# A change to a kernel

A Trainium2 kernel in raw Bass. Each change is traced through the code before it is run; then its result is given, and at the end why.

## The inputs

From the reference program:

~~~python
kernel_name = 'mk_sandwich_d2_jaxref_r8_f634f7'
~~~

The reference program's inputs, by name, type and shape:

~~~text
L0_attn_x: float32 [2, 512, 256]
L0_attn_rms_w: float32 [256]
L0_attn_wq: float32 [256, 256]
L0_attn_bq: float32 [256]
L0_attn_wk: float32 [256, 256]
L0_attn_bk: float32 [256]
L0_attn_wv: float32 [256, 256]
L0_attn_bv: float32 [256]
L0_attn_wo: float32 [256, 256]
L0_attn_bo: float32 [256]
L0_ffn_router_w: float32 [8, 256]
L0_ffn_down_w: float32 [8, 16, 256]
L0_ffn_up_w: float32 [8, 256, 16]
L1_attn_wq: float32 [256, 256]
L1_attn_wk: float32 [256, 256]
L1_attn_wv: float32 [256, 256]
L1_attn_wo: float32 [256, 256]
L1_attn_lq1: float32 [32]
L1_attn_lk1: float32 [32]
L1_attn_lq2: float32 [32]
L1_attn_lk2: float32 [32]
L1_ffn_router_w: float32 [256, 64]
L1_ffn_router_bias: float32 [64]
L1_ffn_wg: float32 [64, 256, 64]
L1_ffn_wu: float32 [64, 256, 64]
L1_ffn_wd: float32 [64, 64, 256]
L1_ffn_swg: float32 [2, 256, 256]
L1_ffn_swu: float32 [2, 256, 256]
L1_ffn_swd: float32 [2, 256, 256]
~~~

## The kernel

This version passes the check below. Parts that the changes do not touch are left out, as marked.

~~~python
from contextlib import ExitStack
import numpy as np
import concourse.bass as bass
from concourse import mybir
P = 128
B, S, D = 2, 512, 256
TOK = B * S
NT = TOK // P
TB = S // P
KT = D // P
HEADS0, HD0 = 16, 16
ROT = HD0 // 2
# ... lines 13 to 20 left out
LAMBDA_INIT = 0.2
NEG = -1.0e30
SLOT = (32, 64)
GROUPS = (4, 8)
CHUNKS = ((0,), (1, 3), (2,))
OFF = {0: 0, 1: 0, 3: S - P, 2: 0}
WIDTH = tuple(max(OFF[j] + S - P * j for j in tiles) for tiles in CHUNKS)
NCH = len(CHUNKS)
QSTEPS = 2 * NCH
QUADS = MAPS // 4
PSLOTS = 4
STEPS = QUADS * QSTEPS
WEIGH_AT = (5, 7, 8)
# ... lines 34 to 57 stand in the diff
TILE_AT = ((0, 1, 2, 3), (0, 6, 7, 8))
NORM_AT, MORE_AT, PARTS_AT, LOW_AT, TURNED_AT, STORE_AT = (1, 1), (1, 2), (2, 2), (2, 3), (2, 5), (3, 5)
OUT1, LN5, ADD5, NORM6, TURN3, ROUTE, ROUTED_EXP = 0, 3, 8, 14, 15, 16, 19
AFTER1 = ROUTED_EXP + 1
def apart(b, i):
    return b == 1 and i < 1
BESIDE01 = {step: (LN1, ADD1) if step == LN1 else (step,) for step in range(PREP) if step <= LAST_STEP and step != ADD1}
BETWEEN = ((1, 0), (0, ADD3), (1, 1), (1, 2), (0, NORM4), (1, 3), (0, TURN2), (1, 4), (0, PREP), (1, 5), (0, PREP + 1),
           (0, PREP + 2), (1, LN1), (0, PREP + 3), (0, PREP + 4), (1, ADD1), (0, PREP + 5), (0, PREP + 6))
PREP_AT = 18
BESIDE10 = {0: (NORM2,), 2: (TURN1,), 4: (INNER,), 5: (EXPS,), 7: (GATED,), 9: (UP,), 10: (LN3,), 12: (ADD3,), 14: (NORM4,), 16: (TURN2,)}
BESIDE10.update({PREP_AT + n: (PREP + n,) for n in range(TILE_AT[1][TB - 1] + STORE_AT[0] + 1)})
BESIDE11 = {step: (step,) for step in range(AFTER1)}
def plan():
    def beside(l, b, stage, b2, steps):
        for step in range(max(LAST_STEP, *steps) + 1):
            if step <= LAST_STEP:
                yield "attend", l, b, step
            for late in steps.get(step, ()):
                yield stage, 0, b2, late
    for step in range(max(LAST_STEP + 1, MAX_STEPS)):
        yield "attend", 0, 0, step
    yield from beside(0, 1, "after0", 0, BESIDE01)
    for b, step in BETWEEN:
# ... lines 82 to 84 left out
    for step in range(AFTER1):
# ... lines 86 to 96 left out
RING = 24
def lead(i):
    return U + i // 6
OWN = NT
MAGIC = 12582912.0
def opening():
    yield "qk", 0
    yield "v", 0
    yield "parts", 0
    yield "qk", 1
    yield "v", 1
    yield "qk", 2
    yield "turn", 0
# ... lines 110 to 119 stand in the diff
            for at, kind, n in between[i]:
                if at == pair:
                    yield kind, n
    yield "again", TB - 1
def build(nc, x, rms_w, wqkv0, bqkv0, wo0, bo0, wrd0, up0, wqkv1, wo1, lvec, router1, rbias1, wgu1, wd1,
          wsgu, wsd, rope, ident_in, mask_in, before_in, out, h_dram, y_dram):
    f32, f32r, bf16, f16 = mybir.dt.float32, mybir.dt.float32r, mybir.dt.bfloat16, mybir.dt.float16
    u32, i32 = mybir.dt.uint32, mybir.dt.int32
    ALU, ACT, AX = mybir.AluOpType, mybir.ActivationFunctionType, mybir.AxisListType
    ctx = ExitStack()
    with ctx:
        def sb(name, shape, dt=f32):
            return ctx.enter_context(nc.sbuf_tensor(name, shape, dt))
        def at(name, offset, shape, dt):
# ... lines 134 to 136 left out
        X = sb("X", [P, NT, D])
        H = sb("H", [P, NT, D])
        XN = sb("XN", [P, NT, D])
        XT = sb("XT", [P, B, KT, S])
        QK = sb("QK", [P, 2, 2 * D])
        RA = sb("RA", [P, 2 * D])
        RB = sb("RB", [P, 2 * D])
        QP0 = sb("QP0", [P, B, TB, 2 * D])
        KP0 = sb("KP0", [P, 2, 2 * D])
        QKP1 = QP0[:, :, :, :].rearrange("p b t c -> p b (t c)").rearrange(
            "p r (a c) -> p r a c", a=2)
        arena = sb("arena", [P, 3 * 8192])
        base = nc.lookup_mloc(arena).addr
# ... lines 150 to 156 stand in the diff
        WD = arena[:, E1 * KT * P:E1 * KT * P + E1 // 2 * D]
        VA = sb("VA", [P, NT, HEADS0, 32])
        V1 = VA[:, :, :, :].rearrange("p t h c -> p t (h c)")[:, :, 0:D]
        OT = sb("OT", [P, 4, S])
        ones32 = sb("ones32", [P, 32])
        ident = sb("ident", [P, P])
        rope_sb = sb("rope_sb", [P, TB, 4, ROT])
        wq_sb = sb("wq_sb", [P, KT, 3 * D])
        wo_sb = sb("wo_sb", [P, KT, D])
        bqkv_sb = sb("bqkv_sb", [P, 3 * D])
        bo_sb = sb("bo_sb", [P, D])
        rms_sb = sb("rms_sb", [P, KT])
        wrd_sb = sb("wrd_sb", [P, KT, E0 + E0 * I0])
# ... lines 170 to 195 left out
        NA, NB = KP0[:, 0, :], KP0[:, 1, :]
        RA0, RB0 = (RA[:, :], RA[:, :]), (RB[:, :], RB[:, :])
        q0 = QP0[:, :, :, :].rearrange("p b t c -> p (b t c)")
# ... lines 199 to 201 left out
        kf = KP0[:, :, :].rearrange("p r c -> p (r c)")
# ... lines 203 to 205 left out
        SG = RB[:, :].rearrange("p (r c) -> p r c", r=4)
        vf = VA[:, :, :, :].rearrange("p t h c -> p (t h c)")
# ... lines 208 to 222 left out
        WSD = QK[:, :, :].rearrange("p a c -> p (a c)").rearrange("p (n c) -> p n c", n=NSB)
# ... lines 224 to 230 left out
        before = sb("before", [P, P], bf16)
# ... lines 232 to 237 left out
        count2, slots2, upto, past, step2 = (bqkv_sb[:, PAIRS * a:PAIRS * (a + 1)] for a in range(5))
        slot0 = bqkv_sb[:, 5 * PAIRS:7 * PAIRS].rearrange("p (g a) -> p g a", a=2)
# ... lines 240 to 249 left out
        spare = bqkv_sb[:, 7 * PAIRS:7 * PAIRS + NTILE]
# ... lines 251 to 259 left out
        PSUM = ctx.enter_context(nc.psum_tensor("PSUM", [P, 8, 512], f32))
        def bank(n, k=1):
            return PSUM[:, n:n + k, :].rearrange("p a c -> p (a c)")
# ... lines 263 to 286 left out
        s_qkve = sem("s_qkve")
        s_ve0 = sem("s_ve0")
        s_ss = sem("s_ss")
        s_rs1 = sem("s_rs1")
        s_ro = sem("s_ro")
        s_hi = sem("s_hi")
        s_hi2 = sem("s_hi2")
        s_pad = sem("s_pad")
        s_tps = sem("s_tps")
        s_tev = sem("s_tev")
        s_mps = sem("s_mps")
        s_mrd = sem("s_mrd")
        s_neg = sem("s_neg")
        s_rqps = sem("s_rqps")
        s_rq = sem("s_rq")
# ... lines 302 to 379 left out
        def tunits(l):
            return [(a, 4 * n) for a in (0, 1) for n in range(GROUPS[l] // 4)]
        MUNITS = [(i, n) for i in range(TB) for n in range(HEADS0)]
        def max_ops(step):
            return [(k, kind, tile, head) for k, (at, kind, tile, head) in enumerate(BESIDE) if at == step]
        def max_bank(k):
            return bank(5 + k % MAX_BANKS)
# ... lines 387 to 390 left out
        def project_banks0(c):
            return (2, 3) if c == 1 else (4, 5)
        def prep_tile(b, step, at):
            for i in range(TB):
                if step == PREP + TILE_AT[b][i] + at[apart(b, i)]:
# ... lines 396 to 404 left out
        def high_parts(sc, did, settle, qp, kp, rq, rk, d):
            did(sc.activation(qp[:, :, 0:d].bitcast(f32r), rq, ACT.Copy))
            did(sc.activation(kp[:, :, 0:d].bitcast(f32r), rk, ACT.Copy))
            did(sc.activation(qp[:, :, d:2 * d].bitcast(f32r), rq, ACT.Copy))
            did(sc.activation(kp[:, :, 2 * d:3 * d].bitcast(f32r), rk, ACT.Copy), s_hi)
        def high_parts1(sc, did, qp, kp, rq, rk, d):
            did(sc.activation(qp[:, :, 0:d].bitcast(f32r), rq, ACT.Copy))
            did(sc.activation(kp[:, :, 0:d].bitcast(f32r), rk, ACT.Copy), s_hi)
# ... lines 413 to 415 left out
        def low_parts(pool, qp, kp, rq, rk, d):
            pool.tensor_tensor(qp[:, :, 2 * d:3 * d], rq, qp[:, :, 0:d], ALU.subtract)
            pool.tensor_tensor(kp[:, :, d:2 * d], rk, kp[:, :, 0:d], ALU.subtract).then_inc(s_pad, 1)
        def parts0(c):
            qp = QP0[:, c // TB, c % TB, :].rearrange("p (h c) -> p h c", c=32)
            kp = KP0[:, c % 2, :].rearrange("p (h c) -> p h c", c=32)
            ra = QK[:, 1, c % 2 * D:(c % 2 + 1) * D].rearrange("p (h f) -> p h f", f=ROT)
            return qp, kp, ra[:, 0:16, :], ra[:, 16:32, :], ROT
        def parts1(c):
            qp = QKP1[:, c % 2, 1, :].rearrange("p (h c) -> p h c", c=64)
            kp = QKP1[:, c % 2, 0, :].rearrange("p (h c) -> p h c", c=64)
            q16 = QK[:, c % 2, :].rearrange("p (m d) -> p m d", d=HH)
            return qp, kp, q16[:, 0:16, :], q16[:, 16:32, :], HH
        def at_step(step):
            q, r = divmod(step, QSTEPS)
            return q, r // 2, r % 2
        def weighs_at(step):
            for r, chunk in zip(WEIGH_AT, range(NCH)):
                q, rest = divmod(step - r, QSTEPS)
# ... lines 435 to 437 left out
        def quad_at(step, at):
            q, rest = divmod(step - at, QSTEPS)
            return q if not rest and 0 <= q < QUADS else None
        def weighed(at, q):
            return NCH * (QUADS * at + q + 1)
        @block.sync
        def _(sp):
            sp.dma_start(X[:, 0:TB, :], x[0:S, :].rearrange("(t p) d -> p t d", p=P)).then_inc(s_x0, 16)
            sp.dma_start(ident[:, :], ident_in).then_inc(s_id, 16)
# ... lines 447 to 449 left out
            sp.dma_start(bqkv_sb[:, :], bqkv0.partition_broadcast(P)).then_inc(s_wc, 16)
# ... lines 451 to 469 left out
            sp.wait_ge(s_tps, 2 * NT + 4 * NT)
# ... lines 471 to 498 left out
        def _(pool):
            pool.memset(unread[:, :], 0.0)
            pool.memset(PR[:, 1, 0, 0:D], 0.0).then_inc(s_zero, 1)
            pool.memset(VA[:, :, :, :], 0.0).then_inc(s_fill, 1)
            pool.memset(KP0[:, :, :], 0.0).then_inc(s_fill, 1)
            pool.memset(QP0[:, :, :, :], 0.0)
            pool.wait_ge(s_fill, 2)
            pool.memset(VA[:, :, :, HD0:HD0 + 1], 1.0)
            pool.memset(KP0[:, :, :].rearrange("p r (h c) -> p r h c", c=32)[:, :, :, 3 * ROT:3 * ROT + 2], 1.0).then_inc(s_pool, 1)
            pool.iota(iota_f[:, :], [[1, E1]], base=0, channel_multiplier=0,
                      allow_small_or_imprecise_dtypes=True)
            pool.iota(iotaf[:, :], [[1, P]], base=1, channel_multiplier=0,
                      allow_small_or_imprecise_dtypes=True)
            pool.iota(tokid[:, :], [[P, NT]], base=-TOK, channel_multiplier=1,
                      allow_small_or_imprecise_dtypes=True)
            pool.iota(spread[:, :], [[1, 1]], base=-TOK, channel_multiplier=TOK // P,
# ... lines 515 to 523 stand in the diff
                tiles = PR[:, (NCH * (QUADS * at + q) + chunk) % PSLOTS, 2 * half:2 * half + 2, :]
                pool.wait_ge(s_p, at * STEPS + step + 1)
                for j in CHUNKS[chunk]:
                    diag = tiles[:, :, OFF[j]:OFF[j] + P]
                    ins = pool.affine_select(diag, diag, [[0, 2], [1, P]], ALU.is_ge, 0.0, base=0, channel_multiplier=-1)
                ins.then_inc(s_mk, 1)
            def after0(b, step):
                if (b, step) == (0, ADD3):
                    pool.wait_ge(s_rqps, 2 * TB)
                    pool.memset(QP0[:, :, :, :], 0.0).then_inc(s_padz, 1)
                i = prep_tile(b, step, LOW_AT)
                if i is not None:
                    c = b * TB + i
# ... lines 537 to 542 stand in the diff
                if stage == "attend":
                    attend(l, b, step)
                elif stage == "after0":
                    after0(b, step)
            for b in range(B):
                pool.wait_ge(s_hd[b], 16)
            pool.wait_ge(s_idx, 1)
            for i in range(NTILE):
                if i == U:
                    pool.wait_ge(s_wk, 1)
                if i >= lead(i):
                    pool.wait_ge(s_tx, i - lead(i) + 1)
                pool.indirect_dma_start(out=XGR[i % RING], out_offset=None, in_=h_dram,
# ... lines 556 to 558 left out
            for j in range(NC):
# ... lines 560 to 567 left out
                elif c == 0:
# ... lines 569 to 578 left out
        def _(pe):
            def turn_tokens(k, b, first):
                pe.wait_ge(s_xn[b], k + 1)
                for kt in range(KT):
                    for i in range(TB):
                        mm = pe.transpose(bank(first + kt)[:, i * P:(i + 1) * P],
                                          XN[:, b * TB + i, kt * P:(kt + 1) * P], ident[:, :])
                mm.then_inc(s_xtps[b], 1)
            def project_qk(b, i, qk):
                for kt in range(KT):
                    pe.matmul(qk, XT[:, b, kt, i * P:(i + 1) * P], wq_sb[:, kt, 0:2 * D],
                              start=(kt == 0), stop=(kt == KT - 1))
            def project_v(b, i, v):
                for kt in range(KT):
                    mm = pe.matmul(v[:, 0:D], XT[:, b, kt, i * P:(i + 1) * P],
                                   wq_sb[:, kt, 2 * D:3 * D], start=(kt == 0), stop=(kt == KT - 1))
                mm.then_inc(s_qkv, 1)
            def turn_padded0(b, i, again):
                c = b * TB + i
                pe.wait_ge(s_pad, c + 1)
                for n, (q, g0) in enumerate(tunits(0)):
                    u = 2 * c + n
                    if u >= 2:
                        pe.wait_ge(s_tev, u - 1)
                    if again and n == 0:
                        pe.wait_ge(s_rq, again)
                    src = QP0[:, b, i, :] if q else KP0[:, c % 2, :]
                    for g in range(4):
                        mm = pe.transpose(turn_bank(c, n)[:, g * P:(g + 1) * P], src[:, g * P:(g + 1) * P], ident[:, :])
                    mm.then_inc(s_tps, 1)
            def maxima(b, i, n, o):
                g, row = slot(0, n)
# ... lines 611 to 616 stand in the diff
                    mm = pe.transpose(o[:, g * P:(g + 1) * P], QP0[:, b, i, g * P:(g + 1) * P], ident[:, :])
                mm.then_inc(s_rqps, 1)
            def weigh(l, b, q, chunk):
                at = 2 * l + b
                c = QUADS * at + q
                pe.wait_ge(s_mk, at * STEPS + QSTEPS * q + 2 * (chunk + 1))
                if c and chunk == 0:
                    pe.wait_ge(s_pve, c if l or c <= QUADS else c - 1)
                for j in CHUNKS[chunk]:
                    for ones in range(1 + l):
                        for k in range(4):
                            m = map_of(l, 4 * q + k)
                            if ones:
                                o, lhs = bank(5), ones32[:, :]
                            elif l:
                                o, lhs = bank(4), V1[:, b * TB + j, m // 2 * HD1:(m // 2 + 1) * HD1]
                            else:
                                o, lhs = weigh_bank(b, q), VA[:, b * TB + j, m, :]
                            mm = pe.matmul(o[32 * k:32 * k + 32, j * P:S], lhs,
                                           PR[:, (NCH * c + chunk) % PSLOTS, k, OFF[j]:OFF[j] + S - j * P],
                                           start=(j == 0), stop=(j == CHUNKS[-1][-1]), tile_position=(0, 32 * k))
                mm.then_inc(s_pv, 1)
            def scores(l, b, step):
                c = (2 * l + b) * STEPS + step
                if c >= 2:
                    pe.wait_ge(s_p, c - 1)
                q, chunk, half = at_step(step)
                for j in CHUNKS[chunk]:
                    for k in (2 * half, 2 * half + 1):
                        g, row = slot(l, map_of(l, 4 * q + k))
                        mm = pe.matmul(bank(k)[:, OFF[j]:OFF[j] + S - j * P], KTr[row:row + SLOT[l], b, g, j * P:(j + 1) * P],
                                       QT[row:row + SLOT[l], b, g, j * P:S], start=True, stop=True)
# ... lines 649 to 654 stand in the diff
                    pe.wait_ge(s_tevk, 2 * TB * (b + 1))
                    pe.wait_ge(s_ve, TB * (b + 1))
                if step < STEPS:
                    scores(l, b, step)
                if l == 0 and b == 0 and step < MAX_STEPS:
                    max_beside(step)
                if weighs_at(step):
                    weigh(l, b, *weighs_at(step))
# ... lines 663 to 676 stand in the diff
                    tiles, at, n = (2 * r, 2 * r + 1), OUT0 + 3 * r, b * TB // 2 + r
                    if step == at:
                        if r == 0:
                            pe.wait_ge(s_pve, 4 * (b + 1))
                        else:
                            pe.wait_ge(s_ont, n)
                            pe.wait_ge(s_woe, n)
                        for t in range(2):
                            for g in range(4):
                                mm = pe.transpose(bank(lo + t)[:, g * P:(g + 1) * P],
                                                  OT[:, g, tiles[t] * P:(tiles[t] + 1) * P], ident[:, :])
                        mm.then_inc(s_otps, 1)
                    if step == at + 1:
                        pe.wait_ge(s_on, n + 1)
                        for kt in range(KT):
                            for t in range(2):
                                mm = pe.transpose(bank(lo)[:, (2 * kt + t) * P:(2 * kt + t + 1) * P],
                                                  XN[:, b * TB + tiles[t], kt * P:(kt + 1) * P], ident[:, :])
                        mm.then_inc(s_ontps, 1)
                    if step == at + 2:
# ... lines 697 to 712 left out
                if step == GATED:
                    pe.wait_ge(s_aw, b + 1)
                    for i in range(TB):
                        mm = pe.transpose(bank(lo)[:, i * P:(i + 1) * P], RB0[b][:, i * P:(i + 1) * P], ident[:, :])
# ... lines 717 to 727 left out
                if i is not None:
# ... lines 729 to 732 left out
                    else:
                        pe.wait_ge(s_qkve1, c)
                        pe.wait_ge(s_ve, c)
                        if apart(b, i - 1):
                            pe.wait_ge(s_tevk, 2 * c)
                            pe.wait_ge(s_tev, 2 * NT + 2 * c)
                    project_qk(b, i, bank(6))
                    project_v(b, i, bank(7))
                i = prep_tile(b, step, TURNED_AT)
                if i is not None:
                    c = b * TB + i
                    pe.wait_ge(s_pad, NT + c + 1)
# ... lines 745 to 748 left out
                    elif i == b:
                        pe.wait_ge(s_p, (b + 2) * STEPS)
                    for half in range(2):
                        for q in range(2):
                            had = 2 * c + half if apart(b, i) and half else 2 * (c - 1) + half + 1
                            if apart(b, i) and not half or i == b and not apart(b, i):
                                had = 0
                            if had and q:
                                pe.wait_ge(s_tev, 2 * NT + had)
                            elif had:
                                pe.wait_ge(s_tevk, had)
                            for g in range(4):
                                mm = pe.transpose(bank(padded_bank(b, i, half, q))[:, g * P:(g + 1) * P],
                                                  QKP1[:, c % 2, q, (4 * half + g) * P:(4 * half + g + 1) * P], ident[:, :])
                            mm.then_inc(s_tps, 1)
            def shared_up(u, parts=(0, 1)):
                if u == 0:
                    pe.wait_ge(s_ws, 32)
                    pe.wait_ge(s_p, 4 * STEPS)
                if u in UP_AFTER and parts[0] == 0:
# ... lines 769 to 774 left out
                for part in parts:
# ... lines 776 to 779 left out
                if parts[-1]:
# ... lines 781 to 787 left out
            def after1(b, step):
                if b:
                    for u in SHARED_AT.get(step, ()):
# ... lines 791 to 816 left out
            turned, again = 0, 0
            for kind, n in opening():
                if kind == "qk":
                    if n < 2:
                        pe.wait_ge(s_xt[n], 1)
                    else:
                        pe.wait_ge(s_qkve, 1 if n == 2 else n)
                    project_qk(n // TB, n % TB, bank(project_banks0(n)[0]))
                if kind == "v":
                    if n >= 2:
                        pe.wait_ge(s_ve0, 1 if n == 2 else n)
                    project_v(n // TB, n % TB, bank(project_banks0(n)[1]))
                if kind == "turn":
                    turn_padded0(n // TB, n % TB, again)
# ... lines 831 to 836 stand in the diff
                    if n == 0:
                        pe.wait_ge(s_mask, 16)
                    if n == 1:
                        pe.wait_ge(s_qkve, 2)
                        pe.wait_ge(s_ve0, 2)
                    if n % (HEADS0 // 2) == 0:
                        pe.wait_ge(s_tev, 2 * (n // (HEADS0 // 2)) + 2)
                    if n >= 2:
# ... lines 845 to 853 stand in the diff
            pe.wait_ge(s_rq, TB)
            pe.wait_ge(s_mrd, len(MUNITS))
            for stage, l, b, step in plan():
                if stage == "attend":
                    attend(l, b, step)
                elif stage == "after0":
                    after0(b, step)
                else:
                    after1(b, step)
            shared_up(4, (0,))
            pe.wait_ge(s_oh, B)
            pe.wait_ge(s_gt, AT_ONCE)
# ... lines 866 to 876 left out
            for n in range(NC):
                if n == 8:
                    pe.wait_ge(s_hi0, 1)
                    pe.transpose(bank(7)[0:NC, 2 * P:3 * P], hi[:, :], ident[:, :]).then_inc(s_tmps, 1)
# ... lines 881 to 889 left out
            def columns(tab, top, i):
                _, v = nc.values_load_multi_w_load_instructions(
                    tab[0:1, i:i + 4], engines=[mybir.EngineType.PE], min_val=0, max_val=top,
                    skip_runtime_bounds_check_because="the pair is at most 31")
# ... lines 894 to 898 left out
            def step(i):
                if i < NTILE:
# ... lines 901 to 903 left out
                    for kt in range(KT):
                        mm = pe.transpose(bank(i % 2)[:, kt * P:(kt + 1) * P], XGR[i % RING][:, kt * P:(kt + 1) * P], ident[:, :])
# ... lines 906 to 938 left out
        def _(sc):
            last = [None, 0]
            counts = {}
            def did(ins, s=None):
                s = s or s_ac
                ins.then_inc(s, 1)
                counts[id(s)] = counts.get(id(s), 0) + 1
                last[:] = [s, counts[id(s)]]
            def settle():
                sc.wait_ge(last[0], last[1])
            def root(src, dst, bias, s):
                did(sc.activation(dst, src, ACT.Ln, bias=bias, scale=1.0))
# ... lines 951 to 962 left out
            def store_padded(b, i, turned, q, g0, o):
                sc.wait_ge(s_tps, turned)
                dst = (QT if q else KTr)[:, b, g0:g0 + 4, i * P:(i + 1) * P]
                did(sc.activation(dst, o.rearrange("p (g c) -> p g c", g=4), ACT.Copy), s_tev)
            def store_again(b, i, o, no):
                sc.wait_ge(s_rqps, b * TB + no + 1)
                did(sc.activation(QT[:, b, 0:4, i * P:(i + 1) * P], o.rearrange("p (g c) -> p g c", g=4), ACT.Copy), s_rq)
            def attend(l, b, step):
                at = 2 * l + b
                if step == 0 and at == 1:
                    sc.wait_ge(s_lamd, 1)
                    did(sc.activation(lam_sb[:, 2:4], lam_sb[:, 0:2], ACT.Exp), s_lame)
                if step < STEPS:
                    q, chunk, half = at_step(step)
                    n = NCH * (QUADS * at + q) + chunk
                    sc.wait_ge(s_sc, at * STEPS + step + 1)
# ... lines 979 to 982 left out
                                      scale=0.5 if l == 0 else 4.0), s_p)
                if quad_at(step, SUM_AT) is not None:
                    sums(l, b, quad_at(step, SUM_AT))
                if at == 0 and step < MAX_STEPS:
                    max_beside(step)
            def sums(l, b, q):
                if l:
                    n = b * 4 + q
                    sc.wait_ge(s_pv, weighed(2 + b, q))
                    if n:
                        sc.wait_ge(s_pve, 8 + n)
                    did(sc.activation(NA, bank(5), ACT.Ln))
# ... lines 995 to 1003 stand in the diff
                    if step == OUT0 + 3 * r + 1:
                        sc.wait_ge(s_ontps, b * TB // 2 + r + 1)
                        did(sc.activation(XT[:, b, :, 2 * r * P:2 * (r + 1) * P],
                                          bank(lo).rearrange("p (k c) -> p k c", k=KT), ACT.Copy), s_ont)
                for k, at in ((1, ADD1), (2, NORM2), (3, ADD3), (4, NORM4)):
                    if step == at:
                        rstd_of(k, b)
                if step == TURN1:
                    store_xt(1, b, lo)
                if step == EXPS:
                    sc.wait_ge(s_lmax, b + 1)
                    did(sc.activation(exl[:, :, b * E0:(b + 1) * E0], shl[:, :, b * E0:(b + 1) * E0], ACT.Exp))
# ... lines 1016 to 1026 left out
                if i is not None:
                    c = b * TB + i
                    sc.wait_ge(s_ro, NT + c + 1)
                    if c == 0:
                        sc.wait_ge(s_padz, 1)
                    if c >= 2:
                        sc.wait_ge(s_tps, 2 * NT + 4 * (c - 1))
# ... lines 1034 to 1040 left out
                if i is not None:
                    c = b * TB + i
                    sc.wait_ge(s_qkv, NT + c + 1)
                    if c >= 2:
                        sc.wait_ge(s_pad, NT + c - 1)
# ... lines 1046 to 1049 left out
                    did(sc.activation(QK[:, c % 2, :], bank(6), ACT.Copy), s_qkve1)
                i = prep_tile(b, step, STORE_AT)
                if i is not None:
                    c = b * TB + i
                    for half in range(2):
                        store_padded(b, i, 2 * NT + 4 * c + 2 * half + 2, 1, 4 * half, bank(padded_bank(b, i, half, 1)))
# ... lines 1056 to 1067 left out
            def after1(b, step):
# ... lines 1069 to 1073 left out
                for k, at in ((5, ADD5), (6, NORM6)):
                    if step == at:
# ... lines 1076 to 1093 left out
            for kind, n in opening():
                if kind == "parts":
                    sc.wait_ge(s_ro, n + 1)
                    if n >= 2:
                        sc.wait_ge(s_tps, 2 * (n - 1))
                    high_parts(sc, did, settle, *parts0(n))
                if kind == "turn":
                    for half in range(2):
                        store_padded(n // TB, n % TB, 2 * n + half + 1, *tunits(0)[half], turn_bank(n, half))
                if kind == "again":
                    store_again(0, n, bank(6), n)
            sc.wait_ge(s_zeroed, 16)
            for stage, l, b, step in plan():
                if stage == "attend":
                    attend(l, b, step)
                elif stage == "after0":
# ... lines 1110 to 1128 left out
            def fetch_up(t):
                if t < NTILE:
                    _, ups[t // 4] = nc.values_load_multi_w_load_instructions(
                        TABG[0:1, t:t + 4], engines=[mybir.EngineType.Activation], min_val=0, max_val=(PAIRS - 1) * KT * 2 * P,
                        skip_runtime_bounds_check_because="the pair is at most 31")
# ... lines 1134 to 1172 left out
        def _(dv):
            last = [None, 0]
            counts = {}
            def did(ins, s=None):
                s = s or s_dv
                ins.then_inc(s, 1)
                counts[id(s)] = counts.get(id(s), 0) + 1
                last[:] = [s, counts[id(s)]]
            def settle():
                dv.wait_ge(last[0], last[1])
            def stats(k, b, src):
                for i in range(TB):
                    did(dv.bn_stats(st[:, b * TB + i, :], src[:, b * TB + i, :]))
# ... lines 1186 to 1189 left out
            def normalise(k, b, src, dst, s=None):
                dv.wait_ge(s_rstd[b], k + 1)
                for i in range(TB):
                    t = b * TB + i
                    did(dv.tensor_scalar(dst[:, t, :], src[:, t, :], mv[:, t, 0:1], rstd[:, t:t + 1],
# ... lines 1195 to 1232 left out
            settle()
            for h in range(B):
                t = slice(h * TB, (h + 1) * TB)
                did(dv.tensor_tensor(H[:, t, :], H[:, t, :], bc(bo_sb[:, :], TB), ALU.add))
            dv.wait_ge(s_ld, 64)
            did(dv.tensor_tensor(lv_sb[:, 0:4:2, :], lv_sb[:, 0:4:2, :], lv_sb[:, 1:4:2, :], ALU.mult))
            settle()
            did(dv.tensor_reduce(lam_sb[:, 0:2], lv_sb[:, 0:4:2, :], AX.X, ALU.add), s_lamd)
            dv.wait_ge(s_pool, 2)
            did(dv.tensor_copy(iota16[:, :], iotaf[:, :]))
            did(dv.tensor_copy(place[0:F1, :], iotaf[0:F1, :]))
            did(dv.tensor_scalar(place[F1:2 * F1, :], iotaf[F1:2 * F1, :], -1.0, None, ALU.mult))
# ... lines 1245 to 1255 stand in the diff
                pairs = QK[:, 0, :].rearrange("p (h f t) -> p h f t", f=ROT, t=2)
                ra = QK[:, 1, c % 2 * D:(c % 2 + 1) * D].rearrange("p (h f) -> p h f", f=ROT)
                rb = RT[:, :].rearrange("p (h f) -> p h f", f=ROT)
                did(dv.tensor_tensor(ra, pairs[:, :, :, 0], bc(rope_sb[:, i, 0, :], 32), ALU.mult))
# ... lines 1260 to 1266 stand in the diff
                dv.wait_ge(s_mps, b * len(MUNITS) + m + 1)
                if b or m >= 2:
                    dv.wait_ge(s_mrd, b * len(MUNITS) + m - 1)
                did(dv.tensor_tensor_reduce(MSK[m % 2][:, 0:nk], o[:, 0:nk], MASKQ[:, S - nk:S], op0=ALU.add, op1=ALU.max,
                                            scale=1.0, scalar=NEG, accum_out=mx[:, c, n:n + 1]), s_mrd)
                if last_head:
                    qp = QP0[:, b, i, :].rearrange("p (n c) -> p n c", c=32)
                    settle()
                    did(dv.tensor_scalar(qp[:, :, 3 * ROT].bitcast(f32r), mx[:, c, :], -1.0, None, ALU.mult))
                    settle()
                    did(dv.scalar_tensor_tensor(out=qp[:, :, 3 * ROT + 1], in0=mx[:, c, :], scalar=-1.0,
                                                in1=qp[:, :, 3 * ROT], op0=ALU.mult, op1=ALU.subtract), s_neg)
            def choose(b, E, k, lg, bias):
                src = lgs[:, :, 0:E]
# ... lines 1281 to 1284 left out
                if bias is not None:
                    did(dv.tensor_tensor(src, lg, bias, ALU.add))
# ... lines 1287 to 1318 left out
                    settle()
                    did(dv.tensor_tensor(XT[:, b, G, :], XT[:, b, G, :], NB, ALU.add), s_pve)
            def attend(l, b, step):
                if (l, b, step) == (0, 1, 0):
                    dv.wait_ge(s_lame, 1)
                    did(dv.tensor_tensor(lam_sb[:, 0:1], lam_sb[:, 3:4], lam_sb[:, 2:3], ALU.subtract))
                    settle()
                    did(dv.tensor_scalar(lam_sb[:, 1:2], lam_sb[:, 0:1], -LAMBDA_INIT, None, ALU.add))
                take_at = TAKE_AT if l or b else SUM_AT
                if quad_at(step, take_at) is not None:
                    evacuate(l, b, quad_at(step, take_at))
                if l == 0 and b == 0 and step < MAX_STEPS:
# ... lines 1331 to 1336 stand in the diff
                lo = after0_bank(b, step)
                shift, gate, soft = RA0[b], RB0[b], exl[:, :, b * E0:(b + 1) * E0]
                for r in range(TB // 2):
                    at, n = OUT0 + 3 * r, b * TB // 2 + r
                    if step == at:
                        dv.wait_ge(s_otps, n + 1)
                        settle()
                        did(dv.reciprocal(den[:, :, :], bank(lo, 2).rearrange("p (t h c) -> p t h c", t=2, c=32)[:, :, :, HD0]))
                        settle()
                        for t in range(2):
                            did(dv.tensor_tensor(XN[:, b * TB + 2 * r + t, :].rearrange("p (q k c) -> p q k c", k=4, c=HD0),
                                                 bank(lo + t).rearrange("p (q k c) -> p q k c", q=4, c=32)[:, :, :, 0:HD0],
                                                 den[:, t, :].rearrange("p (q k) -> p q k", q=4).unsqueeze(3).broadcast_to(
                                                     [P, 4, 4, HD0]), ALU.mult), s_on if t else None)
                    if step == at + 2:
# ... lines 1352 to 1399 left out
                if i is not None:
                    c = b * TB + i
                    q16 = QK[:, c % 2, :].rearrange("p (m d) -> p m d", d=HH)
                    dv.wait_ge(s_rs1, c + 1)
                    did(dv.tensor_tensor(q16, q16, rs1[:, c % 2, :].unsqueeze(2).broadcast_to([P, 32, HH]), ALU.mult), s_ro)
# ... lines 1405 to 1407 left out
                    if c >= 2:
                        dv.wait_ge(s_tps, 2 * NT + 4 * (c - 1))
# ... lines 1410 to 1419 left out
                if i is not None:
                    c = b * TB + i
                    for half in range(2):
                        dv.wait_ge(s_tps, 2 * NT + 4 * c + 2 * half + 1)
# ... lines 1424 to 1434 left out
            def after1(b, step):
# ... lines 1436 to 1456 left out
                        did(dv.max(top[:, i, :], idxf[:, i, :]), s_rte if i == TB - 1 else None)
                    settle()
                    did(dv.tensor_tensor(OHB[b], iota_f[:, :].unsqueeze(1).unsqueeze(1).broadcast_to([P, TB, TOPK1, E1]),
                                         top[:, :, 0:TOPK1].unsqueeze(3).broadcast_to([P, TB, TOPK1, E1]), ALU.is_equal))
                    settle()
                    did(dv.tensor_tensor(PRDB[b][:, :, 0:2, :], OHB[b][:, :, 0:2, :], OHB[b][:, :, 2:4, :], ALU.add))
                    settle()
                    with nc.allow_low_precision(reason="zeros and ones"):
                        did(dv.tensor_tensor(MK[:, t, :], PRDB[b][:, :, 0, :], PRDB[b][:, :, 1, :], ALU.add), s_oh)
                if step == ROUTED_EXP and b == 0:
                    dv.wait_ge(s_rex, b + 1)
                    settle()
# ... lines 1469 to 1475 stand in the diff
                    for m in (2 * n, 2 * n + 1):
                        maxima(0, m, *MUNITS[m], bank(m % 4), MUNITS[m][1] == HEADS0 - 1)
            for stage, l, b, step in plan():
                if stage == "attend":
                    attend(l, b, step)
                elif stage == "after0":
                    after0(b, step)
                else:
                    after1(b, step)
            dv.wait_ge(s_rank, 1)
            per_expert = bank(7)[:, 0:E1].rearrange("p (g a) -> p g a", a=2)
            did(dv.tensor_copy(slot0, per_expert))
# ... lines 1488 to 1530 left out
            for g in range(NC // G1):
# ... lines 1532 to 1539 left out
                if g == 1:
                    settle()
                    did(dv.tensor_scalar(ecol[:, 3:4], ecol[:, 1:2], slot0[:, 0, 1:2], next_slot[:, 0:1], ALU.add, ALU.subtract))
                    did(dv.tensor_scalar(ediag[:, 0:NTILE], ident[:, 0:NTILE], ecol[:, 2:3], None, ALU.mult))
# ... lines 1544 to 1549 left out
                if g == 1:
# ... lines 1551 to 1553 left out
                    did(dv.tensor_scalar(ediag[:, NTILE:2 * NTILE], ident[:, 0:NTILE], ecol[:, 3:4], None, ALU.mult), s_ediag)
# ... lines 1555 to 1667 left out
def constants():
    j = np.arange(ROT, dtype=np.float32)
    freqs = (10000.0 ** (j.astype(np.float64) * (-2.0 / HD0))).astype(np.float32)
# ... lines 1671 to 1706 left out
def kernel(**inputs):
# ... lines 1708 to 1711 left out
    aps = [nc.dram_tensor(f"in_{n}", arrays[n].shape, mybir.dt.float32, kind="ExternalInput").ap() for n in _ORDER]
    out = nc.dram_tensor("out_x", (TOK, D), mybir.dt.float32, kind="ExternalOutput").ap()
# ... lines 1714 to 1718 left out
~~~

## The check

Each version is built for the chip and then run in the instruction-level simulator with its race detector on. The run must end, and the outputs must be finite and agree with the reference within bounds. A version can fail by a data race, a semaphore race, a deadlock, NaN or inf, wrong values, a read of memory that it has not written, or a refusal by the build. The simulator fills memory that was never written with NaN and refuses most reads of bytes that still belong to an earlier tile. The race detector takes semaphore waits and drains, with what follows from them, as order. Queue order serves between TensorE's matmuls and transposes, except in the row-tile case below; on another engine it does not order a compute instruction's write after an earlier compute instruction's read, whatever the distance. It also counts as data races, when nothing orders them, two engines on one PSUM bank and 32-partition quadrant, reads included; two matmuls from different row tiles of one tiling mode into one bank and quadrant; and two Pool instructions in which different Q7 cores both read or both write the same 16 partitions, the cores being counted from each operand's start partition. A wait on an engine's compute instruction covers its earlier compute instructions. Most reads of SBUF or PSUM bytes last written under another tensor's name are refused, padding included.

## Change 1, to the kernel above

~~~diff
--- before.py
+++ after.py
@@ -34,24 +34,31 @@
 SUM_AT, TAKE_AT = 9, 10
 LAST_STEP = STEPS - QSTEPS + TAKE_AT
 MAX_BANKS = 3
-TURN_AT = ((9, 3), (17, 2), (25, 1), (26, 0))
-MAX_STEPS = 27
+OPENED = 4
+PROJECT_AT = {4: 0, 5: 2, 6: 5, 7: 8}
+TURNED_STEP = {4: 3, 5: 5, 6: 8, 7: 11}
+AGAIN_AT = {0: 10, 1: 14, 2: 19, 3: 25}
+MAX_PAIRS = ((4, 0), (4, 0), (5, 0), (6, 0), (6, 0), (7, 0), (7, 0), (8, 1), (8, 1), (9, 0), (9, 1), (10, 1), (10, 1),
+             (11, 1), (11, 1), (12, 2), (12, 2), (13, 1), (13, 2), (14, 2), (14, 2), (15, 2), (15, 2), (16, 3), (16, 3),
+             (17, 2), (17, 3), (18, 3), (19, 3), (20, 3), (21, 3), (23, 3))
+MAX_STEPS = 26
 def max_beside_ops():
-    ops, narrow = [], 0
+    ops, done = [], {}
     for step in range(MAX_STEPS):
-        free = 2 - 2 * (step % 2)
-        if step < STEPS:
-            tile, n = TB - 1 - step // 8, step % 8
-            ops += [(step, "max", tile, 4 * (n // 2) + free + a) for a in range(2)]
-            if step % 3 == 2:
-                ops += [(step, "max", 0, 2 * narrow + a) for a in range(2)]
-                narrow += 1
-        ops += [(step, "turn", tile, None) for at, tile in TURN_AT if at == step]
+        ops += [(step, kind, c, None) for c in range(OPENED, NT) if PROJECT_AT[c] == step for kind in ("qk", "v")]
+        ops += [(step, kind, c, None) for c in range(OPENED, NT) if TURNED_STEP[c] == step for kind in ("keys", "queries")]
+        for at, tile in MAX_PAIRS:
+            if at == step:
+                free = 2 - 2 * (step % 2)
+                n = done[tile, free] = done.get((tile, free), -1) + 1
+                ops += [(step, "max", tile, 4 * n + free + a) for a in range(2)]
+        ops += [(step, "again", tile, None) for tile in range(TB) if AGAIN_AT[tile] == step]
     return ops
 BESIDE = max_beside_ops()
+FIRST_HEAD = {tile: min(k for k, op in enumerate(BESIDE) if op[1:3] == ("max", tile)) for tile in range(TB)}
 LAST_HEAD = {tile: max(k for k, op in enumerate(BESIDE) if op[1:3] == ("max", tile)) for tile in range(TB)}
 MAX_NO = [sum(op[1] == "max" for op in BESIDE[:k]) for k in range(len(BESIDE))]
-TURN_NO = [sum(op[1] == "turn" for op in BESIDE[:k]) for k in range(len(BESIDE))]
+AGAIN_NO = [sum(op[1] == "again" for op in BESIDE[:k]) for k in range(len(BESIDE))]
 OUT0, LN1, ADD1, NORM2, TURN1, INNER, EXPS, GATED, UP = 0, 6, 7, 11, 13, 17, 19, 22, 27
 LN3, ADD3, NORM4, TURN2, PREP = 28, 30, 33, 39, 41
 INNERS = E0 + E0 * I0
@@ -110,10 +117,9 @@
     yield "v", 2
     yield "parts", 1
     between = (((0, "turn", 1), (2, "parts", 2), (3, "qk", 3), (4, "v", 3)),
-               ((0, "turn", 2), (1, "again", 0), (1, "parts", 3), (2, "qk", 4), (3, "v", 4), (5, "parts", 4), (6, "qk", 5)),
-               ((0, "v", 5), (0, "turn", 3), (1, "again", 1), (1, "parts", 5), (3, "turn", 4), (3, "qk", 6), (4, "v", 6),
-                (5, "parts", 6), (6, "turn", 5), (7, "qk", 7)),
-               ((0, "v", 7), (1, "again", 2), (1, "parts", 7), (2, "turn", 6), (4, "turn", 7)))
+               ((0, "turn", 2), (1, "again", 0), (1, "parts", 3)),
+               ((0, "turn", 3), (1, "again", 1)),
+               ((1, "again", 2),))
     for i in range(TB):
         for pair in range(HEADS0 // 2):
             yield "pair", HEADS0 // 2 * i + pair
@@ -150,7 +156,7 @@
         QT = at("QT", base, [P, B, 8, S], f32r)
         KTr = at("KTr", base + 4 * 8192, [P, B, 8, S], f32r)
         PR = at("PR", base + 8 * 8192, [P, PSLOTS, 4, S], f32)
-        RT = arena[:, 4 * 4096:4 * 4096 + D]
+        RT = RB[:, 0:D]
         MASKQ = XN[:, TB:TB + 2, :].rearrange("p t c -> p (t c)")
         MSK = [XN[:, 2 * r:2 * r + 2, :].rearrange("p t c -> p (t c)") for r in range(2)]
         WGU = arena[:, 0:E1 * KT * P]
@@ -515,9 +521,14 @@
                       allow_small_or_imprecise_dtypes=True)
             pool.iota(next_slot[:, :], [[1, 1]], base=1, channel_multiplier=P,
                       allow_small_or_imprecise_dtypes=True).then_inc(s_pool, 1)
-            for c in range(NT):
+            for c in range(OPENED):
                 pool.wait_ge(s_hi, c + 1)
                 low_parts(pool, *parts0(c))
+            def low_beside(step):
+                for c in range(OPENED, NT):
+                    if PROJECT_AT[c] + 2 == step:
+                        pool.wait_ge(s_hi, c + 1)
+                        low_parts(pool, *parts0(c))
             def keep_past(l, b, step):
                 at = 2 * l + b
                 q, chunk, half = at_step(step)
@@ -537,6 +548,8 @@
                     pool.wait_ge(s_hi, NT + c + 1)
                     low_parts(pool, *parts1(c))
             def attend(l, b, step):
+                if (l, b) == (0, 0):
+                    low_beside(step)
                 if step < STEPS:
                     keep_past(l, b, step)
             for stage, l, b, step in plan():
@@ -611,6 +624,13 @@
                 nk = (i + 1) * P
                 pe.matmul(o[:, 0:nk], QT[row:row + 32, b, g, i * P:(i + 1) * P], KTr[row:row + 32, b, g, 0:nk],
                           start=True, stop=True).then_inc(s_mps, 1)
+            def turn_part(c, n, o):
+                b, i = divmod(c, TB)
+                pe.wait_ge(s_pad, c + 1)
+                src = QP0[:, b, i, :] if n else KP0[:, c % 2, :]
+                for g in range(4):
+                    mm = pe.transpose(o[:, g * P:(g + 1) * P], src[:, g * P:(g + 1) * P], ident[:, :])
+                mm.then_inc(s_tps, 1)
             def turn_again(b, i, o, no):
                 pe.wait_ge(s_neg, b * TB + no + 1)
                 for g in range(4):
@@ -649,6 +669,8 @@
                 mm.then_inc(s_sc, 1)
             def attend(l, b, step):
                 if step == 0 and l == 0 and b == 1:
+                    pe.wait_ge(s_tev, 2 * NT)
+                    pe.wait_ge(s_ve0, NT)
                     pe.wait_ge(s_rq, 2 * TB)
                 if step == 0 and l == 1:
                     pe.wait_ge(s_tev, 2 * NT + 2 * TB * (b + 1))
@@ -663,14 +685,29 @@
             def max_beside(step):
                 for k, kind, tile, head in max_ops(step):
                     if k >= MAX_BANKS:
-                        if BESIDE[k - MAX_BANKS][1] == "max":
+                        had, n = BESIDE[k - MAX_BANKS][1:3]
+                        if had == "max":
                             pe.wait_ge(s_mrd, len(MUNITS) + MAX_NO[k - MAX_BANKS] + 1)
+                        elif had == "again":
+                            pe.wait_ge(s_rq, TB + AGAIN_NO[k - MAX_BANKS] + 1)
+                        elif had == "qk":
+                            pe.wait_ge(s_qkve, n + 1)
+                        elif had == "v":
+                            pe.wait_ge(s_ve0, n + 1)
                         else:
-                            pe.wait_ge(s_rq, TB + TURN_NO[k - MAX_BANKS] + 1)
+                            pe.wait_ge(s_tev, 2 * n + (2 if had == "queries" else 1))
                     if kind == "max":
+                        if k == FIRST_HEAD[tile]:
+                            pe.wait_ge(s_tev, 2 * (TB + tile) + 2)
                         maxima(1, tile, head, max_bank(k))
+                    elif kind == "again":
+                        turn_again(1, tile, max_bank(k), AGAIN_NO[k])
+                    elif kind == "qk":
+                        project_qk(tile // TB, tile % TB, max_bank(k))
+                    elif kind == "v":
+                        project_v(tile // TB, tile % TB, max_bank(k))
                     else:
-                        turn_again(1, tile, max_bank(k), TURN_NO[k])
+                        turn_part(tile, 1 if kind == "queries" else 0, max_bank(k))
             def after0(b, step):
                 lo = after0_bank(b, step)
                 for r in range(TB // 2):
@@ -831,6 +868,8 @@
                     turned = n
                 if kind == "again":
                     pe.wait_ge(s_tev, 2 * turned + 1)
+                    if again:
+                        pe.wait_ge(s_rq, again)
                     turn_again(0, n, bank(6), n)
                     again = n + 1
                 if kind == "pair":
@@ -845,9 +884,9 @@
                         pe.wait_ge(s_mrd, 2 * (n - 1))
                     for m in (2 * n, 2 * n + 1):
                         maxima(0, *MUNITS[m], bank(m % 4))
-            pe.wait_ge(s_tev, 2 * NT)
-            pe.wait_ge(s_qkve, NT)
-            pe.wait_ge(s_ve0, NT)
+            pe.wait_ge(s_tev, 2 * OPENED)
+            pe.wait_ge(s_qkve, OPENED)
+            pe.wait_ge(s_ve0, OPENED)
             pe.wait_ge(s_const, 2)
             pe.wait_ge(s_w0, 64)
             pe.wait_ge(s_ld, 64)
@@ -995,9 +1034,18 @@
                     settle()
                     did(sc.activation(NA, NA, ACT.Exp, scale=-1.0), s_na)
             def max_beside(step):
+                for c in range(OPENED, NT):
+                    if PROJECT_AT[c] + 1 == step:
+                        sc.wait_ge(s_ro, c + 1)
+                        sc.wait_ge(s_tps, 2 * (c - 1))
+                        high_parts(sc, did, settle, *parts0(c))
                 for k, kind, tile, head in max_ops(step):
-                    if kind == "turn":
-                        store_again(1, tile, max_bank(k), TURN_NO[k])
+                    if kind == "again":
+                        store_again(1, tile, max_bank(k), AGAIN_NO[k])
+                    if kind == "keys":
+                        store_padded(tile // TB, tile % TB, 2 * tile + 1, *tunits(0)[0], max_bank(k))
+                    if kind == "queries":
+                        store_padded(tile // TB, tile % TB, 2 * tile + 2, *tunits(0)[1], max_bank(k))
             def after0(b, step):
                 lo = after0_bank(b, step)
                 for r in range(TB // 2):
@@ -1245,11 +1293,11 @@
             did(dv.tensor_copy(before[:, :], RA[:, 0:P]), s_const)
             dv.wait_ge(s_pool, 1)
             dv.wait_ge(s_wc, 64)
-            def prepare0(b, i):
-                c = b * TB + i
+            def prepare0(c, qk, v):
+                i = c % TB
                 dv.wait_ge(s_qkv, c + 1)
                 settle()
-                did(dv.tensor_tensor(QK[:, 0, :], bank(project_banks0(c)[0]), bqkv_sb[:, 0:2 * D], ALU.add), s_qkve)
+                did(dv.tensor_tensor(QK[:, 0, :], qk, bqkv_sb[:, 0:2 * D], ALU.add), s_qkve)
                 settle()
                 if c >= 2:
                     dv.wait_ge(s_pad, c - 1)
@@ -1260,7 +1308,7 @@
                 did(dv.tensor_tensor(rb, pairs[:, :, :, 1], bc(rope_sb[:, i, 1, :], 32), ALU.mult))
                 settle()
                 did(dv.tensor_tensor(ra, ra, rb, ALU.add), s_ro)
-                did(dv.tensor_tensor(VA[:, c, :, 0:HD0], bank(project_banks0(c)[1])[:, 0:D].rearrange("p (h c) -> p h c", c=HD0),
+                did(dv.tensor_tensor(VA[:, c, :, 0:HD0], v[:, 0:D].rearrange("p (h c) -> p h c", c=HD0),
                                      bqkv_sb[:, 2 * D:3 * D].rearrange("p (h c) -> p h c", c=HD0), ALU.add), s_ve0)
             def maxima(b, m, i, n, o, last_head):
                 nk, c = (i + 1) * P, b * TB + i
@@ -1331,6 +1379,8 @@
                     max_beside(step)
             def max_beside(step):
                 for k, kind, tile, head in max_ops(step):
+                    if kind == "v":
+                        prepare0(tile, max_bank(k - 1), max_bank(k))
                     if kind == "max":
                         maxima(1, MAX_NO[k], tile, head, max_bank(k), k == LAST_HEAD[tile])
             def after0(b, step):
@@ -1469,7 +1519,7 @@
                     weights(b)
             for kind, n in opening():
                 if kind == "parts":
-                    prepare0(n // TB, n % TB)
+                    prepare0(n, bank(project_banks0(n)[0]), bank(project_banks0(n)[1]))
                 if kind == "pair":
                     if n == 0:
                         dv.wait_ge(s_mask, 16)
~~~

### Trace

1. The hunks in order.
 - The schedule constants: OPENED, PROJECT_AT, TURNED_STEP, AGAIN_AT and MAX_PAIRS, with MAX_STEPS going from 27 to 26. BESIDE gets the kinds qk, v, keys, queries, max and again.
 - `opening()` stops projecting after tile 3.
 - RT moves from the arena to `RB[:, 0:D]`.
 - Pool gets `low_beside`.
 - PE gets `turn_part`, new waits at (0,1), a wider `max_beside`, an extra s_rq wait in "again", and final waits at OPENED.
 - ScalarE does high_parts and store_padded in `max_beside`.
 - DVE `prepare0(c, qk, v)` takes its banks as arguments and is also called from `max_beside`.

2. Does the schedule cover every head once? Heads are `4 * n + free + a`, with free 2 on even steps and 0 on odd.
 - Tile 0: even steps 4,4,6,6, odd 5,7,7,9.
 - Tile 1: 8,8,10,10 and 9,11,11,13.
 - Tile 2: 12,12,14,14 and 13,15,15,17.
 - Tile 3: 16,16,18,20 and 17,19,21,23.
 Each parity has four pairs, so n runs 0..3 and all 16 heads appear. The last heads fall at 9, 13, 17 and 23, before AGAIN_AT 10, 14, 19 and 25. MAX_STEPS 26 includes step 25.

3. Opening. `between` gives turn 1, parts 2, qk 3, v 3; then turn 2, again 0, parts 3; then turn 3, again 1; then again 2; and again 3 at the end. Turn 3 needs `s_pad` 4, from Pool's c=3. That needs s_hi 4 from ScalarE, whose wait is s_tps 4 (turn 1). Pair 24 needs s_tev 8, which turn 3's stores supply. Agains 1, 2 and 3 follow without turns between 1 and 3, all into bank 6. Is bank 6 emptied between them? The added `pe.wait_ge(s_rq, again)` orders each after the previous store_again.

4. Does the projection of tile 4 have its input? Opening's "qk" 1 executes `pe.wait_ge(s_xt[n], 1)` with n = 1, which is batch 1's XT. PE has therefore waited on it. The weights were used already.

5. BESIDE by hand, banks 5 + k%3.
 - Step 0: k0 qk4 (5), k1 v4 (6).
 - Step 2: k2 qk5 (7), k3 v5 (5).
 - Step 3: k4 keys4 (6), k5 queries4 (7).
 - Step 4: k6..k9 max.
 - Step 5: k10 qk6 (6), k11 v6 (7), k12 keys5 (5), k13 queries5 (6), k14 and k15 max.
 The first three have no bank wait, but PE passed s_rq 4, s_mrd 64, s_tev 8, s_qkve 4 and s_ve0 4, which empty the opening's banks.

6. Bank reuse. k3 waits s_qkve 5, k4 s_ve0 5, k5 s_qkve 6, k6 s_ve0 6, k7 s_tev 9, k8 s_tev 10, k9 s_mrd 65. Each is the increment of the instruction that reads that bank: the bias add for qk, the VA add for v, the ScalarE copy for keys and queries. `prepare0(tile, max_bank(k - 1), max_bank(k))` always has qk at k-1, since they are emitted as a pair. No two engines meet on a bank here.

7. Deadlock for c=4. PE at step 0 increments s_qkv to 5. DVE at step 0 waits s_qkv 5 and s_pad 3, and gives s_ro 5. ScalarE at step 1 waits s_ro 5 and s_tps 6, and gives s_hi 5. Pool at step 2 gives s_pad 5. PE `turn_part` at step 3 waits s_pad 5. Pool before that has only keep_past 0 and 1, which wait s_p 1 and 2. No edge points to a later step.

8. Middle trip, c=6. PE at step 5 runs k13, which waits s_qkve 7. That comes from DVE's step 5 prepare0, after PE's own v6 at k11. k14 then waits s_ve0 7, for which DVE needs s_pad 5 (Pool step 2). k15 waits s_tev 11, from ScalarE's step 5 after exp 5, whose scores PE issued first. ScalarE at step 6 waits s_tps 10 (tile 4 turned at step 3) and Pool at step 7 waits s_hi 7. PE step 8 then has s_pad 7.

9. Last trip, c=7. Step 8 issues qk7, v7, keys6, queries6; queries6 waits s_qkve 8, the first part of prepare0(7), whose s_qkv 8 is already issued. DVE's s_pad 6 comes from Pool step 4. ScalarE step 9 waits s_tps 12 (tile 5, step 5), Pool step 10 gives s_pad 8, and PE turns at step 11. The weigh of quad 0 ends at PE step 8, before DVE's step 9 evacuate. Quad 1's chunk 0 at step 11 needs only s_pve 1.

10. Counts. `turn_part` increments s_tps to 2c+1 and 2c+2, the numbers passed as `2 * tile + 1` and `2 * tile + 2`. `tunits(0)` is [(0,0),(1,0)], so keys go to KTr and queries to QT, four groups each. FIRST_HEAD waits s_tev 2*(4+tile)+2 = 10, 12, 14, 16, covering all keys up to that tile. s_neg and s_rqps rise in tile order 0..3, as AGAIN_NO does.

11. RT. Byte 65536 of the arena is PR slot 0, live under exp from step 0, so RT had to leave. Is RB free? The printed uses are SG, RB0 and layer-1 work, after attend(0,0). rb is written by DVE, settled, then read by DVE, under the RB name. The next prepare0 settles before rewriting, which the Trainium skill's vector page calls for, since it says the pipeline drain does not make same-engine visibility safe. Any use of RB in left-out setup lines cannot be judged.

12. KP0 and QK reuse. high_parts of c overwrites KP0[c%2] after s_tps 2(c-1), so both transposes of c-2 are complete. DVE rewrites ra's half after s_pad c-1, which follows Pool's and, through s_hi, ScalarE's reads of c-2. QP0 of batch 1 is written by DVE at a last head after s_mps, which covers the queries' transpose.

13. Does store_again clobber QT under maxima? It waits s_rqps for a transpose that PE issued after all that tile's maxima; a wait on an engine's compute instruction covers its earlier compute instructions. Matmuls of different row tiles in one bank are separated by these same evacuation waits, as the skill's PSUM page requires.

14. Entry to (0,1). PE waits s_tev 16, s_ve0 8 and s_rq 8. s_neg 8, awaited by the last turn_again, covers all DVE maxima. VA, QT and KTr of batch 1 are complete, and banks 5 to 7 are empty.

15. Operands: DVE takes one PSUM input with an SBUF bias, Pool touches SBUF only. prepare0 uses only c and i, with no stray b. The sync queue's weight reload waits are left out; no printed line makes them depend on the opening's end.

16. Weighing: no fault was found. The riskiest access is the bank 6 reuse by queries5 at step 5 while tile 6 is prepared; `pe.wait_ge(s_qkve, n + 1)` closes it. Remaining doubt lies in left-out users of RB and left-out sync waits. The forecast is a pass.

Verdict before the run: it passes the check (chance of passing: 84 in 100).

### Result

The version passed the check. It also gave the right result on a Trainium2 chip.

## Why change 1 passed

A near version failed with a data race:

~~~text
PsumBankConflict: PSUM bank conflict (core 0): PE WRITE(PSUM) and the earlier Activation READ(PSUM) both use PSUM bank 6, partitions 0-31, and nothing orders them: the earlier instruction is Activation instruction #38 and engine PE is only synchronized with Activation instructions through #37.
Prior Instruction I-4636 : ACT Activation wait:S[s_rqps]>=2 out=[dt.float32r@QT_49_set+128:[[8192, 128], [512, 4], [1, 128]]] in=[dt.float32@PSUM_set+3072:[[4096, 128], [1, 512]], 0, 1, 0] func=ActivationFunctionType.Copy  update:S[s_rq]++1
[cut]
~~~

From that version to this one:

~~~diff
--- before.py
+++ after.py
@@ -869,4 +869,6 @@
                 if kind == "again":
                     pe.wait_ge(s_tev, 2 * turned + 1)
+                    if again:
+                        pe.wait_ge(s_rq, again)
                     turn_again(0, n, bank(6), n)
                     again = n + 1
~~~

The opening now ends with `again` 1, 2 and 3, and no `turn` stands between them. All three write `bank(6)`, and ScalarE's `store_again` empties it. In the earlier kernel, `turn` entries stood between the agains of the printed schedule, and `turn_padded0` waited there: `if again and n == 0: pe.wait_ge(s_rq, again)`. The change removes those turns. That protection now remains only between again 0 and again 1, through turn 3.

`turn_again` itself waits on `s_neg`, which DVE raises; that says nothing of ScalarE. The added `if again: pe.wait_ge(s_rq, again)` makes PE wait for the previous store.

The near version lacks just this. Its message names Activation #38, `wait:S[s_rqps]>=2`, writing `QT` at +128 and raising `s_rq`: the store of again 1. PE was ordered only through #37. The message does not give the PE write's id, but PE's next write of bank 6 after again 1 is again 2's transposes, since the pairs between use banks 0 to 3. The rule is the message's and the PSUM page's: two engines on one bank and quadrant need an order.

In PE's `max_beside`, and in the waits ahead of the loop for its first three entries, each reuse of banks 5 to 7 waits on its last reader: `s_qkve`, `s_ve0`, `s_tev`, `s_mrd` or `s_rq`. The passing run raised no conflict there, and the version was right on the chip.

The trace in hindsight. The forecast was right. Step 3 decided it: it asked whether bank 6 is emptied between agains 1, 2 and 3, and closed on the added wait, which the near version's message confirms.

Step 9 has one false phrase, "needs only s_pve 1": `weigh` also waits on `s_mk`, 6 + 2 = 8 for quad 1, chunk 0. Pool's step 7 supplies that, so nothing changes. Step 11 is right that the settle is needed, but the vector page it cites measures a read after a write; the rule for rewriting RB after it was read is the check's, that queue order does not order a write after an earlier read.

Step 16 ranked queries5's reuse of bank 6 as riskiest; its count is sound, but the shown failure lay in step 3's place. Steps 11 and 15 left open the unprinted uses of RB and the sync waits; the pass settles both for the simulator, and the right result on the chip agrees.

To carry over. When a change removes work that stood between two writes of one PSUM bank, list the waits that went with it, and check that the later TensorE write still waits for the engine that read the bank last.
